# A change to a kernel

A Trainium2 kernel in raw Bass. Each change is traced through the code before it is run; then its result is given, and at the end why.

## The inputs

The reference program's inputs, by name, type and shape:

~~~text
x: float32 [6250, 256]
src: int32 [200000]
dst: int32 [200000]
L0_gnn_Wq: float32 [256, 256]
L0_gnn_bq: float32 [256]
L0_gnn_Wk: float32 [256, 256]
L0_gnn_bk: float32 [256]
L0_gnn_Wv: float32 [256, 256]
L0_gnn_bv: float32 [256]
L0_gnn_Wskip: float32 [256, 256]
L0_gnn_bskip: float32 [256]
L0_gnn_Wo: float32 [256, 256]
L0_gnn_bo: float32 [256]
L0_gnn_W1: float32 [256, 1024]
L0_gnn_b1: float32 [1024]
L0_gnn_W2: float32 [1024, 256]
L0_gnn_b2: float32 [256]
L0_gnn_g1: float32 [256]
L0_gnn_be1: float32 [256]
L0_gnn_g2: float32 [256]
L0_gnn_be2: float32 [256]
~~~

## The kernel

This version passes the check below. Parts that the changes do not touch are left out, as marked.

~~~python
import numpy as np
import concourse.bass as bass
from concourse import mybir
# ... lines 4 to 9 stand in the diff
DVE = mybir.EngineType.DVE
PE = mybir.EngineType.PE
P = 128
N, D, E = 6250, 256, 200000
H, HD, FF = 8, 32, 1024
HC = HD + 1
KC = D // P
FC = FF // P
NT = -(-N // P)
TAIL = N - (NT - 1) * P
J = 4
# ... lines 21 to 27 stand in the diff
BIG = 1e30
SCALE = float(1.0 / np.sqrt(HD))
NTAB = 3 * J
def at(start, count, size):
    return bass.ds(start * size, count * size)
def wait(eng, sem, n):
    if isinstance(n, int) and n <= 0:
        return
    eng.wait_ge(sem, n)
def hold(eng, sem, n, passed):
    if isinstance(n, int) and n <= 0:
        return
    eng.wait_ge(sem, n)
    eng.sem_inc(passed, 1)
def row_bcast(vec, n):
    return bass.AP(vec.tensor, 0, [[0, P], [1, n]])
def project(nc, x, w, kv_dram, Qs, ident, ident_ready):
    with ExitStack() as ctx:
        sb = lambda n, s, d=F32: ctx.enter_context(nc.sbuf_tensor(n, s, d))
        sem = lambda n: ctx.enter_context(nc.semaphore(n))
# ... lines 48 to 54 left out
        psX = ctx.enter_context(nc.psum_tensor("psX", [P, 2, 512], F32))
        psKV = ctx.enter_context(nc.psum_tensor("psKV", [P, 2, 512], F32))
        psQp = ctx.enter_context(nc.psum_tensor("psQp", [P, 2, 512], F32))
        w_in = sem("w_in")
        b_in = sem("b_in")
        x_in = [sem(f"x_in{s}") for s in range(4)]
        xt_ps = sem("xt_ps")
        xt_sb = sem("xt_sb")
        proj_ps = sem("proj_ps")
        q_done = sem("q_done")
        kv_sb = sem("kv_sb")
        kv_out = [sem(f"kv_out{s}") for s in range(4)]
# ... lines 67 to 73 left out
        with nc.Block() as block:
            @block.sync
            def _(sp):
                def load(t, s, n4):
                    wait(sp, xt_ps, t - 3)
                    last = isinstance(t, int) and t == NT - 1
                    rows = TAIL if last else P
                    sp.dma_start(xin[0:rows, s, :], x[bass.ds(t * P, rows), :]).then_inc(x_in[s], 16)
                tiles(sp, load)
            @block.tensor
            def _(pe):
                pe.wait_ge(ident_ready, 2)
                pe.wait_ge(w_in, 3 * 16)
                def step(t, s, n4):
                    n = (n4 // 4) * 16 + 16 if isinstance(n4, int) else n4 * 4 + 16
                    pe.wait_ge(x_in[s], n)
                    wait(pe, xt_sb, t - 1)
                    for c in range(KC):
                        last = nc.tensor.transpose(psX[:, s % 2, c * P:(c + 1) * P], xin[:, s, c * P:(c + 1) * P], ident[:])
                    last.then_inc(xt_ps, 1)
                    pe.wait_ge(xt_sb, t + 1)
                    wait(pe, q_done, t - 1)
                    for c in range(KC):
                        nc.tensor.matmul(psKV[:, s % 2, :], xT[:, s % 2, c, :], wkv[:, c, :], start=c == 0, stop=c == KC - 1)
                    for c in range(KC):
                        last = nc.tensor.matmul(psQp[:, s % 2, 0:D], xT[:, s % 2, c, :], wq[:, c, :], start=c == 0, stop=c == KC - 1)
                    last.then_inc(proj_ps, 1)
                tiles(pe, step)
            @block.scalar
            def _(act):
# ... lines 104 to 109 left out
                def store(t, s, n4):
                    rows = TAIL if isinstance(t, int) and t == NT - 1 else P
                    act.wait_ge(kv_sb, t + 1)
                    act.dma_start(kv_dram[bass.ds(t * P, rows), :], kvo[0:rows, s, :]).then_inc(kv_out[s], 16)
                def step(t, s, n4):
                    act.wait_ge(xt_ps, t + 1)
                    wait(act, proj_ps, t - 1)
                    nc.scalar.copy(xT[:, s % 2].rearrange("p c n -> p (c n)"), psX[:, s % 2, 0:KC * P]).then_inc(xt_sb, 1)
                    if isinstance(t, int) and t == 0:
                        return
                    store(t - 1, (s - 1) % 4, n4)
                tiles(act, step)
                store(NT - 1, (NT - 1) % 4, 0)
                for s in range(4):
                    act.wait_ge(kv_out[s], 16 * len(range(s, NT, 4)))
            @block.vector
            def _(dve):
                dve.wait_ge(b_in, 3 * 16)
                def step(t, s, n4):
                    dve.wait_ge(proj_ps, t + 1)
                    if isinstance(n4, int):
                        if n4:
                            dve.wait_ge(kv_out[s], (n4 // 4) * 16)
                    else:
                        dve.wait_ge(kv_out[s], n4 * 4)
                    nc.vector.tensor_tensor(kvo[:, s, :], psKV[:, s % 2, :], bkv[:], ALU.add).then_inc(kv_sb, 1)
# ... lines 136 to 142 stand in the diff
        padi = sb("padi", [1, 2, GE], I32)
        fl = sb("fl", [1, 2, NG], I32)
        flb = sb("flb", [1, 2, NG], I32)
        flf = sb("flf", [1, 2, NG])
        zrow = sb("zrow", [1, NG])
        cnt = sb("cnt", [1, NG])
# ... lines 149 to 154 stand in the diff
        blk128 = sb("blk128", [P, PC])
        grpi = sb("grpi", [P, PC], I32)
        blki = sb("blki", [P, PC], I32)
        rows = sb("rows", [P, 2, PC, GE], I32)
        dstf = sb("dstf", [P, GE])
        edge = sb("edge", [P, 4, GE])
# ... lines 161 to 166 stand in the diff
        bc_ps = sem("bc_ps")
        rows_in = sem("rows_in")
        grp_ready = sem("grp_ready")
        tq_out = sem("tq_out")
        tq_in = sem("tq_in")
        edge_ready = sem("edge_ready")
        tr_ps = sem("tr_ps")
        tr_sb = sem("tr_sb")
        with nc.Block() as block:
            @block.sync
            def _(sp):
                sp.dma_start(srcp[0:E].rearrange("(a b) -> a b", a=16), src.rearrange("(a b) -> a b", a=16)).then_inc(padded, 16)
                sp.dma_start(dstp[0:E].rearrange("(a b) -> a b", a=16), dst.rearrange("(a b) -> a b", a=16)).then_inc(padded, 16)
                sp.wait_ge(pad_set, 2)
                sp.dma_start(srcp[E:EP][None, :], padi[0:1, 0, 0:EP - E]).then_inc(padded, 16)
                sp.dma_start(dstp[E:EP][None, :], padi[0:1, 1, 0:EP - E]).then_inc(padded, 16)
                with nc.allow_non_contiguous_dma("one element a group"):
                    sp.dma_start(fl[0:1, 0, :], bass.AP(dst.tensor, 0, [[0, 1], [GE, NG]])).then_inc(fl_in, 16)
                    sp.dma_start(fl[0:1, 1, 0:NG - 1], bass.AP(dst.tensor, GE - 1, [[0, 1], [GE, NG - 1]])).then_inc(fl_in, 16)
                    sp.dma_start(fl[0:1, 1, NG - 1:NG], bass.AP(dst.tensor, E - 1, [[0, 1], [1, 1]])).then_inc(fl_in, 16)
# ... lines 187 to 193 stand in the diff
                k = [0]
                def link(ins):
                    k[0] += 1
                    ins.then_inc(v, 1)
                    dve.wait_ge(v, k[0])
# ... lines 199 to 202 left out
                link(nc.vector.tensor_scalar(flb[:], fl[:], 7, None, ALU.arith_shift_right))
                link(nc.vector.tensor_copy(flf[:], flb[:]))
                link(nc.vector.tensor_tensor(cnt[:], flf[:, 1, :], flf[:, 0, :], ALU.subtract))
                link(nc.vector.tensor_scalar(cnt[:], cnt[:], 1.0, None, ALU.add))
                link(nc.vector.tensor_tensor_scan(incl[:], zrow[:], cnt[:], 0.0, ALU.add, ALU.add))
# ... lines 208 to 220 stand in the diff
                link(nc.vector.tensor_scalar(blk128[:], blk[:], float(P), None, ALU.mult))
                link(nc.vector.tensor_scalar(blk[:], blk[:], float(NT - 1), None, ALU.min))
                nc.vector.tensor_copy(blki[:], blk[:]).then_inc(grp_ready, 1)
                for c in range(PC):
                    dve.wait_ge(rows_in, 32 * (c + 1))
                    link(nc.vector.tensor_copy(dstf[:], rows[:, 1, c, :]))
                    nc.vector.tensor_copy(edge[:, 3, :], rows[:, 0, c, :])
                    nc.vector.tensor_scalar(edge[:, 0, :], dstf[:], blk128[:, c:c + 1], None, ALU.subtract)
                    link(nc.vector.tensor_tensor(edge[:, 1, 0:GE - 1], dstf[:, 1:GE], dstf[:, 0:GE - 1], ALU.not_equal))
                    link(nc.vector.tensor_scalar(edge[:, 2, 1:GE], edge[:, 1, 0:GE - 1], -BIG, None, ALU.mult))
                    link(nc.vector.memset(edge[:, 1, P - 1:GE:P], 1.0))
# ... lines 232 to 245 stand in the diff
                    for k, lst in ((0, srcp), (1, dstp)):
                        if c or k:
                            pool.wait_ge(rows_in, 16 * (2 * c + k))
                        nc.gpsimd.indirect_dma_start(
                            rows[:, k, c, :], None, lst.rearrange("(a b) -> a b", b=GE),
                            bass.IndirectOffsetOnAxis(ap=grpi[:, c:c + 1], axis=0)).then_inc(rows_in, 16)
            @block.tensor
            def _(pe):
                pe.wait_ge(edge_ready, 1)
                for k in range(2):
                    last = nc.tensor.matmul(psB[:, k, 0:NG], ones[:], start[:, k, :], start=True, stop=True)
                last.then_inc(bc_ps, 1)
                for c in range(PC):
                    pe.wait_ge(edge_ready, 2 + c)
                    for a in range(4):
# ... lines 261 to 263 left out
                        for j in range(J):
                            last = nc.tensor.transpose(psT[:, a, j * P:(j + 1) * P], edge[:, a, j * P:(j + 1) * P], ident[:])
                        last.then_inc(tr_ps, 1)
def edges(nc, kv_dram, Qs, acc, mx, TAB, IDX, trow, ident, iota_row):
    with ExitStack() as ctx:
# ... lines 269 to 275 stand in the diff
        idx = sb("idx", [P, R, J], I32)
# ... lines 277 to 283 stand in the diff
        absent = sb("absent", [P, J])
        cand = sb("cand", [P, J, H])
        qmax = sb("qmax", [P, H])
        mnew = sb("mnew", [P, 2, H])
        md = sb("md", [P, R, H])
        arg = sb("arg", [P, 2, J * H])
        cf = sb("cf", [P, R, H])
        msg = sb("msg", [P, 2, J, H, HC])
        psQ = ps("psQ", [P, J * D])
        psHT = ps("psHT", [P, 512])
        psO = ps("psO", [P, 2, 512])
        psL = ps("psL", [P, 512])
        psM = ps("psM", [P, 512])
        psS = ps("psS", [P, 512])
        sLT = psL[0:J * H, 0:P]
        sMK = psM[0:J * H, 0:P]
# ... lines 300 to 510 stand in the diff
        sb = lambda n, s, d=F32: ctx.enter_context(nc.sbuf_tensor(n, s, d))
        ps = lambda n, s: ctx.enter_context(nc.psum_tensor(n, s, F32))
        sem = lambda n: ctx.enter_context(nc.semaphore(n))
        wsk = sb("wsk", [P, KC, D])
        wo = sb("wo", [P, KC, D])
# ... lines 516 to 542 left out
        w_in = sem("nw_in")
        x_in = [sem(f"nx_in{s}") for s in range(4)]
        out_done = [sem(f"out_done{s}") for s in range(2)]
        names = "xt_ps xt_sb skip_ps sa_ready sat_ps sat_sb wo_ps x1_ready x1t_ps x1t_sb h_ps h_sb f_ps stat sd_ready o_ready v eps_ok passed".split()
        S = {n: sem("n_" + n) for n in names}
        def tiles(eng, step, group=4):
# ... lines 549 to 554 left out
        with nc.Block() as block:
            @block.sync
            def _(sp):
                for t, d in ((wsk, "Wskip"), (wo, "Wo"), (w1, "W1")):
                    sp.dma_start(t[:], w[d].rearrange("(c p) n -> p c n", p=P)).then_inc(w_in, 16)
                sp.dma_start(w2[:], w["W2"].rearrange("(c p) n -> p c n", p=P)).then_inc(w_in, 16)
# ... lines 561 to 564 left out
                def load(t, s, n4):
                    wait(sp, S["o_ready"], t - 3)
                    r = TAIL if isinstance(t, int) and t == NT - 1 else P
                    sp.dma_start(xin[0:r, s, :], x[bass.ds(t * P, r), :]).then_inc(x_in[s], 16)
                tiles(sp, load)
            @block.tensor
            def _(pe):
                pe.wait_ge(w_in, 12 * 16)
                def turn(dst, src_, ready, n, out_):
                    pe.wait_ge(ready, n)
                    for c in range(KC):
                        last = nc.tensor.transpose(dst[:, c * P:(c + 1) * P], src_[:, c * P:(c + 1) * P], ident[:])
                    last.then_inc(out_, 1)
                def step(t, s, n4):
                    n = (n4 // 4) * 16 + 16 if isinstance(n4, int) else n4 * 4 + 16
                    turn(pX, xin[:, s, :], x_in[s], n, S["xt_ps"])
                    pe.wait_ge(S["xt_sb"], t + 1)
                    for c in range(KC):
                        last = nc.tensor.matmul(pS[:, 0:D], xT[:, c * P:(c + 1) * P], wsk[:, c, :], start=c == 0, stop=c == KC - 1)
                    last.then_inc(S["skip_ps"], 1)
                    turn(pA, sa[:], S["sa_ready"], t + 1, S["sat_ps"])
                    pe.wait_ge(S["sat_sb"], t + 1)
                    for c in range(KC):
                        last = nc.tensor.matmul(pB[:, 0:D], saT[:, c * P:(c + 1) * P], wo[:, c, :], start=c == 0, stop=c == KC - 1)
                    last.then_inc(S["wo_ps"], 1)
                    turn(pC, x1[:], S["x1_ready"], t + 1, S["x1t_ps"])
                    pe.wait_ge(S["x1t_sb"], t + 1)
                    for f in range(FC):
                        for c in range(KC):
                            last = nc.tensor.matmul(pH[:, f // 4, (f % 4) * P:(f % 4 + 1) * P], w1[:, c, f * P:(f + 1) * P], x1T[:, c * P:(c + 1) * P],
                                                    start=c == 0, stop=c == KC - 1)
                        if f % 4 == 3:
                            last.then_inc(S["h_ps"], 1)
                    for f in range(FC):
                        pe.wait_ge(S["h_sb"], t * FC + f + 1)
                        last = nc.tensor.matmul(pF[:, 0:D], hT[:, f, :], w2[:, f, :], start=f == 0, stop=f == FC - 1)
                    last.then_inc(S["f_ps"], 1)
                tiles(pe, step)
            @block.scalar
            def _(act):
# ... lines 605 to 609 left out
                def step(t, s, n4):
                    act.wait_ge(S["xt_ps"], t + 1)
                    nc.scalar.copy(xT[:], pX[:, 0:KC * P]).then_inc(S["xt_sb"], 1)
                    act.wait_ge(S["sat_ps"], t + 1)
                    nc.scalar.copy(saT[:], pA[:, 0:KC * P]).then_inc(S["sat_sb"], 1)
                    root(t * 3 + 1)
                    act.wait_ge(S["x1t_ps"], t + 1)
                    nc.scalar.copy(x1T[:], pC[:, 0:KC * P]).then_inc(S["x1t_sb"], 1)
                    for f in range(FC):
                        act.wait_ge(S["h_ps"], t * 2 + f // 4 + 1)
                        nc.scalar.activation(hT[:, f, :], pH[:, f // 4, (f % 4) * P:(f % 4 + 1) * P], ACT.Relu, bias=b1c[:, f:f + 1]).then_inc(S["h_sb"], 1)
                    root(t * 3 + 2)
                    root(t * 3 + 3)
                tiles(act, step)
            @block.gpsimd
            def _(pool):
                def step(t, s, n4):
                    pool.wait_ge(S["o_ready"], t + 1)
                    r = TAIL if isinstance(t, int) and t == NT - 1 else P
                    pool.dma_start(out[bass.ds(t * P, r), :], ob[0:r, s % 2, :]).then_inc(out_done[s % 2], 16)
# ... lines 630 to 633 left out
            def _(dve):
# ... lines 635 to 637 left out
                def step(t, s, n4):
                    k = [0]
                    def link(ins):
                        k[0] += 1
                        ins.then_inc(S["v"], 1)
                        dve.wait_ge(S["v"], t * PER + k[0])
                    def norm(n, out_, in_):
                        link(nc.vector.bn_stats(st[:], in_))
                        dve.sem_inc(S["passed"], 1)
# ... lines 647 to 650 left out
                    ac = acc[:, bass.ds(t, 1)].rearrange("p a h c -> p (a h) c")
# ... lines 652 to 657 left out
                    nc.vector.tensor_tensor(sa[:], att[:], pS[:, 0:D], ALU.add).then_inc(S["sa_ready"], 1)
# ... lines 659 to 663 left out
                    nc.vector.tensor_tensor(x1[:], x1[:], rows["be1"][:], ALU.add).then_inc(S["x1_ready"], 1)
# ... lines 665 to 672 left out
                    if isinstance(t, int):
                        wait(dve, out_done[s % 2], (t // 2) * 16)
# ... lines 675 to 678 left out
                tiles(dve, step)
def gnn_program(nc, x, src, dst, w, out):
    kv_dram = nc.dram_tensor("kv_table", (N, 2 * D), F32, kind="Internal").ap()
    srcp = nc.dram_tensor("src_padded", (EP,), I32, kind="Internal").ap()
    dstp = nc.dram_tensor("dst_padded", (EP,), I32, kind="Internal").ap()
    tq_dram = nc.dram_tensor("pair_block", (NP,), I32, kind="Internal").ap()
    with ExitStack() as ctx:
# ... lines 686 to 692 stand in the diff
        with ExitStack() as c2:
# ... lines 694 to 702 stand in the diff
                    nc.gpsimd.memset(ones[:], 1.0)
# ... lines 704 to 713 stand in the diff
def kernel(**inputs):
    import numpy as _np
    import concourse.bacc as _bacc
    from concourse import mybir as _mybir
# ... lines 718 to 720 left out
    for name in ["x", "src", "dst"] + ["L0_gnn_" + n for n in _W]:
# ... lines 722 to 728 left out
~~~

## The check

Each version is built for the chip and then run in the instruction-level simulator with its race detector on. The run must end, and the outputs must be finite and agree with the reference within bounds. A version can fail by a data race, a semaphore race, a deadlock, NaN or inf, wrong values, a read of memory that it has not written, or a refusal by the build. The simulator fills memory that was never written with NaN and refuses most reads of bytes that still belong to an earlier tile.

## Change 1, to the kernel above

~~~diff
--- before.py
+++ after.py
@@ -4,6 +4,8 @@
 from concourse.alu_op_type import AluOpType as ALU
 from contextlib import ExitStack
 F32 = mybir.dt.float32
+BF16 = mybir.dt.bfloat16
+I16 = mybir.dt.int16
 I32 = mybir.dt.int32
 ACT = mybir.ActivationFunctionType
 AX = mybir.AxisListType
@@ -21,7 +23,7 @@
 GE = J * P
 NG = -(-E // GE)
 EP = NG * GE
-NQ = -(-(NG + NT - 1) // 4) * 4
+NQ = NG + NT - 1
 PC = -(-NQ // P)
 NP = PC * P
 PAD_DST = 1 << 20
@@ -136,7 +138,7 @@
                     nc.vector.tensor_tensor(Qs[:, bass.ds(t, 1), :].rearrange("p a n -> p (a n)"), psQp[:, s % 2, 0:D], bq[:],
                                             ALU.add).then_inc(q_done, 1)
                 tiles(dve, step)
-def plan(nc, src, dst, srcp, dstp, tq_dram, TAB, IDX, trow, ident, ones, iota_row, pair_no):
+def plan(nc, src, dst, srcp, dstp, tq_dram, TAB, IDX, trow, ident, ones, pair_no):
     with ExitStack() as ctx:
         sb = lambda n, s, d=F32: ctx.enter_context(nc.sbuf_tensor(n, s, d))
         sem = lambda n: ctx.enter_context(nc.semaphore(n))
@@ -149,6 +151,7 @@
         incl = sb("incl", [1, NG])
         start = sb("start", [1, 2, NG])
         cmpb = sb("cmpb", [P, NG])
+        group_no = sb("group_no", [P, NG])
         grp = sb("grp", [P, PC])
         shift = sb("shift", [P, PC])
         blk = sb("blk", [P, PC])
@@ -161,6 +164,7 @@
         psB = ctx.enter_context(nc.psum_tensor("psB", [P, 2, 512], F32))
         psT = ctx.enter_context(nc.psum_tensor("psT", [P, 4, 512], F32))
         padded = sem("padded")
+        numbered = sem("numbered")
         pad_set = sem("pad_set")
         fl_in = sem("fl_in")
         v = sem("v")
@@ -187,7 +191,7 @@
                     sp.wait_ge(grp_ready, 2)
                     sp.dma_start(tq_dram.rearrange("(c p) -> p c", p=P), blki[:]).then_inc(tq_out, 16)
                 sp.wait_ge(tq_out, 16)
-                sp.dma_start(trow[0:1, 0:NP], tq_dram[None, :]).then_inc(tq_in, 16)
+                sp.dma_start(trow[0:1, :], tq_dram[None, 0:NQ]).then_inc(tq_in, 16)
                 sp.wait_ge(tq_in, 16)
             @block.vector
             def _(dve):
@@ -208,13 +212,14 @@
                 link(nc.vector.tensor_tensor(start[:, 0, :], incl[:], cnt[:], ALU.subtract))
                 nc.vector.tensor_tensor(start[:, 1, :], flf[:, 0, :], start[:, 0, :], ALU.subtract).then_inc(edge_ready, 1)
                 dve.wait_ge(bc_ps, 1)
+                dve.wait_ge(numbered, 1)
                 for c in range(PC):
                     link(nc.vector.tensor_scalar(cmpb[:], psB[:, 0, 0:NG], pair_no[:, c:c + 1], None, ALU.is_le))
                     link(nc.vector.tensor_reduce(grp[:, c:c + 1], cmpb[:], AX.X, ALU.add))
                 link(nc.vector.tensor_scalar(grp[:], grp[:], -1.0, None, ALU.add))
                 nc.vector.tensor_copy(grpi[:], grp[:]).then_inc(grp_ready, 1)
                 for c in range(PC):
-                    link(nc.vector.tensor_scalar(cmpb[:], iota_row[:, 0:NG], grp[:, c:c + 1], None, ALU.is_equal))
+                    link(nc.vector.tensor_scalar(cmpb[:], group_no[:], grp[:, c:c + 1], None, ALU.is_equal))
                     link(nc.vector.tensor_tensor(cmpb[:], psB[:, 1, 0:NG], cmpb[:], ALU.mult))
                     link(nc.vector.tensor_reduce(shift[:, c:c + 1], cmpb[:], AX.X, ALU.add))
                 link(nc.vector.tensor_tensor(blk[:], shift[:], pair_no[:], ALU.add))
@@ -232,14 +237,16 @@
                     nc.vector.memset(edge[:, 2, 0:GE:P], -BIG).then_inc(edge_ready, 1)
                     for a in range(4):
                         dve.wait_ge(tr_ps, c * 4 + a + 1)
-                        got = psT[:, a, :].rearrange("p (j g) -> p g j", j=J)
+                        to = min((c + 1) * P, NQ)
+                        got = psT[:, a, :].rearrange("p (j g) -> p g j", j=J)[:, 0:to - c * P, :]
                         if a < 3:
-                            out = TAB[:, c * P:(c + 1) * P, a * J:(a + 1) * J]
+                            out = TAB[:, c * P:to, a * J:(a + 1) * J]
                         else:
-                            out = IDX[:, c * P:(c + 1) * P, :]
+                            out = IDX[:, c * P:to, :]
                         nc.vector.tensor_copy(out, got).then_inc(tr_sb, 1)
             @block.gpsimd
             def _(pool):
+                nc.gpsimd.iota(group_no[:], [[1, NG]], base=0, channel_multiplier=0, allow_small_or_imprecise_dtypes=True).then_inc(numbered, 1)
                 pool.wait_ge(padded, 4 * 16)
                 pool.wait_ge(grp_ready, 1)
                 for c in range(PC):
@@ -269,7 +276,7 @@
         sb = lambda n, s, d=F32: ctx.enter_context(nc.sbuf_tensor(n, s, d))
         ps = lambda n, s: ctx.enter_context(nc.psum_tensor(n, s, F32))
         sem = lambda n: ctx.enter_context(nc.semaphore(n))
-        R = 4
+        R = 6
         kv = sb("kv", [P, R, J, 2 * D])
         cols = sb("cols", [P, R, 2 * J])
         brkb = sb("brkb", [P, R, J, H])
@@ -277,7 +284,7 @@
         oh = sb("oh", [P, R, J, P])
         ohT = sb("ohT", [P, R, J, P])
         prod = sb("prod", [P, J * D])
-        lg = sb("lg", [P, 2, J * H])
+        lg = sb("lg", [P, 3, J * H])
         msk = sb("msk", [J * H, 2, P])
         run = sb("run", [J * H, 2, P])
         last9 = sb("last9", [P, R, J, H + 1])
@@ -300,211 +307,209 @@
         sST = psS[:, 256:256 + J * H]
         sNM = psS[:, 288:288 + J * (H + 1)]
         sME = psS[:, 336:336 + J * H]
-        names = ("cols_ready idx_ready oh_ready oht_ps oht_sb q_half l_ready prod_a mask_ps mask_sb lt_ps scan_done st_ps sl_ready "
-                 "nmax_ps m_ready mexp_ps arg_ready p_ready c_ready msg_ready seg_ps acc_scaled acc_done absent_ok cand_ok qmax_ok mnew_ok passed").split()
+        names = ("cols_ready idx_ready sq_ready oh_ready oht_ps oht_sb q_half prod_half l_ready mask_ps mask_sb lt_ps scan_done st_ps sl_ready "
+                 "nmax_ps absent_ok cand_ok qmax_ok mnew_ok m_ready m_kept mexp_ps arg_ready p_ready c_ready msg_ready seg_ps acc_scaled acc_done passed").split()
         S = {n: sem(n) for n in names}
         kv_in = [sem(f"kv_in{s}") for s in range(R)]
         init = sem("init")
-        def steps(eng, step, lead, load=None):
-            for i in range(4):
-                step(i, i, load(i) if load else None)
-            with eng.Fori(4, NQ - 3, 4) as i:
+        FIRST, LEAD, LAG = 7, 4, 4
+        TURNS = (NQ - LEAD - FIRST) // R
+        def steps(eng, step, load=None):
+            for i in range(-LEAD, FIRST):
+                step(i, i, load(i) if load else None, 0, None)
+            with eng.Fori(0, TURNS) as turn:
+                i = eng.snap(turn * R + FIRST)
                 ts = load(i) if load else None
-                for s in range(4):
-                    step(i + s, s, ts)
-            for i in range(NQ, NQ + lead):
-                step(i, i % 4, load(i) if load else None)
+                for s in range(R):
+                    step(i + s, FIRST + s, ts, s, turn)
+            for i in range(FIRST + R * TURNS, NQ + LAG):
+                step(i, i, load(i) if load else None, 0, None)
         def has(i, k):
             return not isinstance(i, int) or 0 <= i + k < NQ
-        def group(i, slot):
-            return (i // 4 + 1) * 64 if isinstance(i, int) else (i - slot) * 16 + 64
+        def read_blocks(engine, i, first, n):
+            if isinstance(i, int):
+                ks = [k for k in range(first, first + n) if 0 <= i + k < NQ]
+                if not ks:
+                    return {}
+                _, ts = nc.values_load_multi_w_load_instructions(trow[0:1, i + ks[0]:i + ks[-1] + 1], engines=[engine], min_val=0, max_val=NT - 1)
+                return dict(zip(ks, ts))
+            _, ts = nc.values_load_multi_w_load_instructions(trow[0:1, bass.ds(i + first, n)], engines=[engine], min_val=0, max_val=NT - 1)
+            return {first + k: ts[k] for k in range(n)}
         with nc.Block() as block:
             @block.gpsimd
             def _(pool):
-                def step(i, s, _):
+                def step(i, s, ts, off, turn):
+                    if not has(i, 0):
+                        return
+                    s = s % R
                     hold(pool, S["idx_ready"], i + 1, S["passed"])
                     hold(pool, S["msg_ready"], i - R + 1, S["passed"])
                     for j in range(J):
                         nc.gpsimd.indirect_dma_start(
                             kv[:, s, j, :], None, kv_dram[:, :],
                             bass.IndirectOffsetOnAxis(ap=idx[:, s, j:j + 1], axis=0)).then_inc(kv_in[s], 16)
-                steps(pool, step, 0)
+                steps(pool, step)
             @block.scalar
             def _(act):
                 def columns(q, s):
+                    s = s % R
                     ent = TAB[:, bass.ds(q, 1), :]
+                    nc.scalar.copy(idx[:, s, :], IDX[:, bass.ds(q, 1), :].rearrange("p a n -> p (a n)")).then_inc(S["idx_ready"], 1)
                     nc.scalar.copy(cols[:, s, :], ent[:, :, 0:2 * J].rearrange("p a n -> p (a n)"))
                     nc.scalar.copy(last9[:, s, :, H:H + 1], ent[:, :, J:2 * J].rearrange("p a n -> p n a"))
                     nc.scalar.copy(brkb[:, s], ent[:, :, 2 * J:3 * J].rearrange("p a n -> p n a").to_broadcast([P, J, H])).then_inc(S["cols_ready"], 1)
-                    nc.scalar.copy(idx[:, s, :], IDX[:, bass.ds(q, 1), :].rearrange("p a n -> p (a n)")).then_inc(S["idx_ready"], 1)
-                def step(i, s, _):
+                def onehot(q, s):
+                    s = s % R
+                    act.wait_ge(S["cols_ready"], q + 1)
+                    wait(act, S["seg_ps"], q - R + 1)
+                    for j in range(J):
+                        last = nc.scalar.activation(oh[:, s, j, :], iota_row[:], ACT.Square, bias=cols[:, s, j:j + 1], scale=-1.0)
+                    last.then_inc(S["sq_ready"], 1)
+                    act.wait_ge(S["sq_ready"], q + 1)
+                    nc.scalar.activation(oh[:, s], oh[:, s], ACT.Relu, bias=1.0, scale=-1.0).then_inc(S["oh_ready"], 1)
+                def step(i, s, ts, off, turn):
+                    if has(i, 1):
+                        act.wait_ge(S["oht_ps"], i + 2)
+                        wait(act, S["mexp_ps"], i + 2 - R)
+                        nc.scalar.copy(ohT[:, (s + 1) % R], psHT[:].rearrange("p (j n) -> p j n", j=J)).then_inc(S["oht_sb"], 1)
                     if has(i, 0):
                         act.wait_ge(S["mask_ps"], i + 1)
                         wait(act, S["scan_done"], i - 1)
                         nc.scalar.copy(msk[:, s % 2, :], sMK).then_inc(S["mask_sb"], 1)
-                    if has(i, 1):
-                        act.wait_ge(S["oht_ps"], i + 2)
-                        nc.scalar.copy(ohT[:, (s + 1) % 4].rearrange("p j n -> p (j n)"), psHT[:]).then_inc(S["oht_sb"], 1)
-                    if has(i, -1):
-                        act.wait_ge(S["m_ready"], i)
-                        nc.scalar.activation(cf[:, (s - 1) % 4, :], md[:, (s - 1) % 4, :], ACT.Exp, scale=SCALE).then_inc(S["c_ready"], 1)
-                        act.wait_ge(S["arg_ready"], i)
-                        wait(act, S["seg_ps"], i - 2)
-                        nc.scalar.activation(msg[:, (s - 1) % 2, :, :, HD:HC], arg[:, (s - 1) % 2, :].rearrange("p (j h a) -> p j h a", j=J, a=1),
+                    if has(i, -2):
+                        act.wait_ge(S["m_ready"], i - 1)
+                        nc.scalar.activation(cf[:, (s - 2) % R, :], md[:, (s - 2) % R, :], ACT.Exp, scale=SCALE).then_inc(S["c_ready"], 1)
+                    if has(i, 4):
+                        wait(act, S["nmax_ps"], i - 1)
+                        columns(i + 4, s + 4)
+                    if has(i, 2):
+                        onehot(i + 2, s + 2)
+                    if has(i, -2):
+                        act.wait_ge(S["arg_ready"], i - 1)
+                        wait(act, S["seg_ps"], i - 3)
+                        nc.scalar.activation(msg[:, s % 2, :, :, HD:HC], arg[:, s % 2, :].rearrange("p (j h a) -> p j h a", j=J, a=1),
                                              ACT.Exp, scale=SCALE).then_inc(S["p_ready"], 1)
-                    if has(i, 3) and has(i, -1):
-                        columns(i + 3, (s + 3) % 4)
                 act.wait_ge(init, 1)
-                for q in range(3):
-                    columns(q, q)
-                act.wait_ge(S["oht_ps"], 1)
-                nc.scalar.copy(ohT[:, 0].rearrange("p j n -> p (j n)"), psHT[:]).then_inc(S["oht_sb"], 1)
-                columns(3, 3)
-                steps(act, step, 1)
+                steps(act, step)
             @block.tensor
             def _(pe):
-                def onehot_T(q, s):
-                    pe.wait_ge(S["oh_ready"], q + 1)
-                    wait(pe, S["oht_sb"], q)
-                    for j in range(J):
-                        last = nc.tensor.transpose(psHT[:, j * P:(j + 1) * P], oh[:, s, j, :], ident[:])
-                    last.then_inc(S["oht_ps"], 1)
                 def expand_q(q, s, t, half):
                     if half == 0:
                         pe.wait_ge(S["oht_sb"], q + 1)
-                    wait(pe, S["prod_a"], 2 * q - 1 + half)
+                    wait(pe, S["prod_half"], 2 * q - 1 + half)
                     for j in (2 * half, 2 * half + 1):
-                        last = nc.tensor.matmul(psQ[:, j * D:(j + 1) * D], ohT[:, s, j, :],
+                        last = nc.tensor.matmul(psQ[:, j * D:(j + 1) * D], ohT[:, s % R, j, :],
                                                 Qs[:, bass.ds(t, 1), :].rearrange("p a n -> p (a n)"), start=True, stop=True)
                     last.then_inc(S["q_half"], 1)
-                def load(i):
-                    _, ts = nc.values_load_multi_w_load_instructions(trow[0:1, bass.ds(i + 1, 4)] if not isinstance(i, int) else trow[0:1, i + 1:i + 5],
-                                                                     engines=[PE], min_val=0, max_val=NT - 1)
-                    return ts
-                def step(i, s, ts):
-                    t = None if ts is None else ts[s if not isinstance(i, int) else 0]
-                    p, s1, s2 = (s - 1) % 4, (s + 1) % 4, (s - 2) % 4
+                def step(i, s, ts, off, turn):
+                    t = ts.get(off + 1)
                     if has(i, -1):
                         pe.wait_ge(S["l_ready"], i)
-                        nc.tensor.transpose(sLT, lg[:, p % 2, :], ident[:]).then_inc(S["lt_ps"], 1)
+                        nc.tensor.transpose(sLT, lg[:, (s - 1) % 3, :], ident[:]).then_inc(S["lt_ps"], 1)
                     if has(i, 0):
+                        pe.wait_ge(S["cols_ready"], i + 1)
                         wait(pe, S["mask_sb"], i)
-                        nc.tensor.matmul(sMK, brkb[:, s].rearrange("p j h -> p (j h)"), ident[:], start=True, stop=True).then_inc(S["mask_ps"], 1)
+                        nc.tensor.transpose(sMK, brkb[:, s % R].rearrange("p j h -> p (j h)"), ident[:]).then_inc(S["mask_ps"], 1)
                     if has(i, 1):
-                        onehot_T(i + 1, s1)
+                        pe.wait_ge(S["oh_ready"], i + 2)
+                        wait(pe, S["oht_sb"], i + 1)
+                        for j in range(J):
+                            last = nc.tensor.transpose(psHT[:, j * P:(j + 1) * P], oh[:, (s + 1) % R, j, :], ident[:])
+                        last.then_inc(S["oht_ps"], 1)
+                    if has(i, -4):
+                        pe.wait_ge(S["msg_ready"], i - 3)
+                        wait(pe, S["acc_done"], i - 5)
+                        for j in range(J):
+                            last = nc.tensor.matmul(psO[:, s % 2, 0:H * HC], oh[:, (s - 4) % R, j, :], msg[:, s % 2, j].rearrange("p h c -> p (h c)"),
+                                                    start=j == 0, stop=j == J - 1)
+                        last.then_inc(S["seg_ps"], 1)
                     if has(i, -1):
                         hold(pe, S["scan_done"], i, S["passed"])
-                        nc.tensor.transpose(sST, run[:, p % 2, :], ident[0:J * H, 0:J * H]).then_inc(S["st_ps"], 1)
+                        wait(pe, S["arg_ready"], i - 2)
+                        nc.tensor.transpose(sST, run[:, (s - 1) % 2, :], ident[0:J * H, 0:J * H]).then_inc(S["st_ps"], 1)
                     if has(i, 1):
-                        expand_q(i + 1, s1, t, 0)
+                        expand_q(i + 1, s + 1, t, 0)
                     if has(i, -1):
                         pe.wait_ge(S["sl_ready"], i)
                         for j in range(J):
-                            last = nc.tensor.matmul(sNM[:, j * (H + 1):(j + 1) * (H + 1)], oh[:, p, j, :], last9[:, p, j, :], start=True, stop=True)
+                            last = nc.tensor.matmul(sNM[:, j * (H + 1):(j + 1) * (H + 1)], oh[:, (s - 1) % R, j, :], last9[:, (s - 1) % R, j, :], start=True, stop=True)
                         last.then_inc(S["nmax_ps"], 1)
                     if has(i, 1):
-                        expand_q(i + 1, s1, t, 1)
-                    if has(i, -1):
-                        pe.wait_ge(S["m_ready"], i)
+                        expand_q(i + 1, s + 1, t, 1)
+                    if has(i, -2):
+                        pe.wait_ge(S["m_ready"], i - 1)
                         for j in range(J):
-                            last = nc.tensor.matmul(sME[:, j * H:(j + 1) * H], ohT[:, p, j, :], mnew[:, p % 2, :], start=True, stop=True)
+                            last = nc.tensor.matmul(sME[:, j * H:(j + 1) * H], ohT[:, (s - 2) % R, j, :], mnew[:, s % 2, :], start=True, stop=True)
                         last.then_inc(S["mexp_ps"], 1)
-                    if has(i, -2):
-                        pe.wait_ge(S["msg_ready"], i - 1)
-                        wait(pe, S["acc_done"], i - 3)
-                        for j in range(J):
-                            last = nc.tensor.matmul(psO[:, s2 % 2, 0:H * HC], oh[:, s2, j, :], msg[:, s2 % 2, j].rearrange("p h c -> p (h c)"),
-                                                    start=j == 0, stop=j == J - 1)
-                        last.then_inc(S["seg_ps"], 1)
-                onehot_T(0, 0)
-                _, t0 = nc.values_load_multi_w_load_instructions(trow[0:1, 0:1], engines=[PE], min_val=0, max_val=NT - 1)
-                expand_q(0, 0, t0[0], 0)
-                expand_q(0, 0, t0[0], 1)
-                steps(pe, step, 2, load)
+                steps(pe, step, lambda i: read_blocks(PE, i, 1, R))
             @block.vector
             def _(dve):
-                def onehot(q, s):
-                    dve.wait_ge(S["cols_ready"], q + 1)
-                    wait(dve, S["seg_ps"], q - 3)
-                    for j in range(J):
-                        last = nc.vector.tensor_scalar(oh[:, s, j, :], iota_row[:, 0:P], cols[:, s, j:j + 1], None, ALU.is_equal)
-                    last.then_inc(S["oh_ready"], 1)
-                def load(i):
-                    if isinstance(i, int):
-                        lo = max(i - 3, 0)
-                        n = min(i, NQ + 3) - lo + 1
-                        _, ts = nc.values_load_multi_w_load_instructions(trow[0:1, lo:lo + 4], engines=[DVE], min_val=0, max_val=NT - 1)
-                        return {k - i: ts[k - lo] for k in range(lo, i) if k < NQ}
-                    _, ts = nc.values_load_multi_w_load_instructions(trow[0:1, bass.ds(i - 3, 6)], engines=[DVE], min_val=0, max_val=NT - 1)
-                    return {k - 3: ts[k] for k in range(6)}
-                def step(i, s, ts):
-                    off = 0 if isinstance(i, int) else s
-                    p, s1, s2, s3 = (s - 1) % 4, (s + 1) % 4, (s - 2) % 4, (s - 3) % 4
+                def logits_half(i, s, half):
+                    dve.wait_ge(S["q_half"], i * 2 + 1 + half)
+                    cs, js = slice(2 * half * D, (2 * half + 2) * D), slice(2 * half, 2 * half + 2)
+                    nc.vector.tensor_tensor(prod[:, cs].rearrange("p (j n) -> p j n", j=2), psQ[:, cs].rearrange("p (j n) -> p j n", j=2),
+                                            kv[:, s % R, js, 0:D], ALU.mult).then_inc(S["prod_half"], 1)
+                def message_half(s3, half):
+                    js = slice(2 * half, 2 * half + 2)
+                    return nc.vector.tensor_tensor(msg[:, s3 % 2, js, :, 0:HD], kv[:, s3 % R, js, D:2 * D].rearrange("p j (h c) -> p j h c", h=H),
+                                                   msg[:, s3 % 2, js, :, HD:HC].to_broadcast([P, 2, H, HD]), ALU.mult)
+                def step(i, s, ts, off, turn):
                     if has(i, 0):
-                        dve.wait_ge(kv_in[s], group(i, s))
-                        dve.wait_ge(S["q_half"], i * 2 + 1)
+                        dve.wait_ge(kv_in[s % R], (s // R + 1) * J * 16 if turn is None else turn * (J * 16) + (s // R + 1) * J * 16)
                         wait(dve, S["l_ready"], i)
-                        nc.vector.tensor_tensor(prod[:, 0:2 * D].rearrange("p (j n) -> p j n", j=2), psQ[:, 0:2 * D].rearrange("p (j n) -> p j n", j=2),
-                                                kv[:, s, 0:2, 0:D], ALU.mult).then_inc(S["prod_a"], 1)
+                        logits_half(i, s, 0)
                     if has(i, -1):
                         dve.wait_ge(S["lt_ps"], i)
                         dve.wait_ge(S["mask_sb"], i)
-                        nc.vector.tensor_tensor_scan(run[:, p % 2, :], msk[:, p % 2, :], sLT, -BIG, ALU.add, ALU.max).then_inc(S["scan_done"], 1)
+                        nc.vector.tensor_tensor_scan(run[:, (s - 1) % 2, :], msk[:, (s - 1) % 2, :], sLT, -BIG, ALU.add, ALU.max).then_inc(S["scan_done"], 1)
                     if has(i, 0):
-                        dve.wait_ge(S["q_half"], i * 2 + 2)
-                        nc.vector.tensor_tensor(prod[:, 2 * D:4 * D].rearrange("p (j n) -> p j n", j=2), psQ[:, 2 * D:4 * D].rearrange("p (j n) -> p j n", j=2),
-                                                kv[:, s, 2:4, 0:D], ALU.mult).then_inc(S["prod_a"], 1)
-                    if has(i, 1):
-                        onehot(i + 1, s1)
+                        logits_half(i, s, 1)
+                    if has(i, -2):
+                        node_maxima(i, s, ts[off - 2])
+                    if has(i, 0):
+                        dve.wait_ge(S["prod_half"], i * 2 + 2)
+                        nc.vector.tensor_reduce(lg[:, s % 3, :], prod[:].rearrange("p (g c) -> p g c", c=HD), AX.X, ALU.add).then_inc(S["l_ready"], 1)
                     if has(i, -1):
                         dve.wait_ge(S["st_ps"], i)
-                        nc.vector.tensor_tensor(last9[:, p, :, 0:H], sST.rearrange("p (j h) -> p j h", j=J),
-                                                cols[:, p, J:2 * J].rearrange("p (j a) -> p j a", a=1).to_broadcast([P, J, H]), ALU.mult).then_inc(S["sl_ready"], 1)
-                    if has(i, 0):
-                        dve.wait_ge(S["prod_a"], i * 2 + 2)
-                        nc.vector.tensor_reduce(lg[:, s % 2, :], prod[:].rearrange("p (g c) -> p g c", c=HD), AX.X, ALU.add).then_inc(S["l_ready"], 1)
-                    if has(i, -1):
-                        t = ts[off - 1]
-                        mcur = mx[:, bass.ds(t, 1), :].rearrange("p a h -> p (a h)")
-                        dve.wait_ge(S["nmax_ps"], i)
-                        nm = sNM.rearrange("p (j h) -> p j h", j=J)
-                        nc.vector.tensor_scalar(absent[:].rearrange("p (j a) -> p j a", a=1), nm[:, :, H:H + 1], BIG, -BIG, ALU.mult, ALU.add).then_inc(S["absent_ok"], 1)
-                        dve.wait_ge(S["absent_ok"], i)
-                        nc.vector.tensor_tensor(cand[:], nm[:, :, 0:H], absent[:].rearrange("p (j a) -> p j a", a=1).to_broadcast([P, J, H]), ALU.add).then_inc(S["cand_ok"], 1)
-                        dve.wait_ge(S["cand_ok"], i)
-                        nc.vector.tensor_reduce(qmax[:], cand[:].rearrange("p j h -> p h j"), AX.X, ALU.max).then_inc(S["qmax_ok"], 1)
-                        dve.wait_ge(S["qmax_ok"], i)
-                        nc.vector.tensor_tensor(mnew[:, p % 2, :], mcur, qmax[:], ALU.max).then_inc(S["mnew_ok"], 1)
-                        dve.wait_ge(S["mnew_ok"], i)
-                        nc.vector.tensor_tensor(md[:, p, :], mcur, mnew[:, p % 2, :], ALU.subtract).then_inc(S["m_ready"], 1)
-                        dve.wait_ge(S["m_ready"], i)
-                        nc.vector.tensor_tensor(mcur, mnew[:, p % 2, :], mnew[:, p % 2, :], ALU.max)
+                        nc.vector.tensor_tensor(last9[:, (s - 1) % R, :, 0:H], sST.rearrange("p (j h) -> p j h", j=J),
+                                                cols[:, (s - 1) % R, J:2 * J].rearrange("p (j a) -> p j a", a=1).to_broadcast([P, J, H]), ALU.mult).then_inc(S["sl_ready"], 1)
+                    if has(i, -3):
+                        dve.wait_ge(S["p_ready"], i - 2)
+                        m = message_half(s - 3, 0)
                     if has(i, -2):
-                        dve.wait_ge(S["p_ready"], i - 1)
-                        for half in (0, 1):
-                            js = slice(2 * half, 2 * half + 2)
-                            m = nc.vector.tensor_tensor(msg[:, s2 % 2, js, :, 0:HD], kv[:, s2, js, D:2 * D].rearrange("p j (h c) -> p j h c", h=H),
-                                                        msg[:, s2 % 2, js, :, HD:HC].to_broadcast([P, 2, H, HD]), ALU.mult)
-                            if half == 0 and has(i, -1):
-                                dve.wait_ge(S["mexp_ps"], i)
-                                nc.vector.tensor_tensor(arg[:, p % 2, :], lg[:, p % 2, :], sME, ALU.subtract).then_inc(S["arg_ready"], 1)
-                        m.then_inc(S["msg_ready"], 1)
-                    elif has(i, -1):
-                        dve.wait_ge(S["mexp_ps"], i)
-                        nc.vector.tensor_tensor(arg[:, p % 2, :], lg[:, p % 2, :], sME, ALU.subtract).then_inc(S["arg_ready"], 1)
+                        dve.wait_ge(S["mexp_ps"], i - 1)
+                        nc.vector.tensor_tensor(arg[:, s % 2, :], lg[:, (s - 2) % 3, :], sME, ALU.subtract).then_inc(S["arg_ready"], 1)
                     if has(i, -3):
-                        ac = acc[:, bass.ds(ts[off - 3], 1)].rearrange("p a h c -> p (a h) c")
-                        dve.wait_ge(S["c_ready"], i - 2)
-                        wait(dve, S["acc_done"], i - 3)
-                        nc.vector.tensor_tensor(ac, ac, cf[:, s3, :].rearrange("p (h a) -> p h a", a=1).to_broadcast([P, H, HC]), ALU.mult).then_inc(S["acc_scaled"], 1)
-                        dve.wait_ge(S["acc_scaled"], i - 2)
-                        dve.wait_ge(S["seg_ps"], i - 2)
-                        nc.vector.tensor_tensor(ac, ac, psO[:, s3 % 2, 0:H * HC].rearrange("p (h c) -> p h c", h=H), ALU.add).then_inc(S["acc_done"], 1)
+                        message_half(s - 3, 1).then_inc(S["msg_ready"], 1)
+                    if has(i, -4):
+                        ac = acc[:, bass.ds(ts[off - 4], 1)].rearrange("p a h c -> p (a h) c")
+                        dve.wait_ge(S["c_ready"], i - 3)
+                        wait(dve, S["acc_done"], i - 4)
+                        nc.vector.tensor_tensor(ac, ac, cf[:, (s - 4) % R, :].rearrange("p (h a) -> p h a", a=1).to_broadcast([P, H, HC]), ALU.mult).then_inc(S["acc_scaled"], 1)
+                        dve.wait_ge(S["acc_scaled"], i - 3)
+                        dve.wait_ge(S["seg_ps"], i - 3)
+                        nc.vector.tensor_tensor(ac, ac, psO[:, s % 2, 0:H * HC].rearrange("p (h c) -> p h c", h=H), ALU.add).then_inc(S["acc_done"], 1)
+                def node_maxima(i, s, t):
+                    q = i - 2
+                    mcur = mx[:, bass.ds(t, 1), :].rearrange("p a h -> p (a h)")
+                    dve.wait_ge(S["nmax_ps"], q + 1)
+                    nm = sNM.rearrange("p (j h) -> p j h", j=J)
+                    nc.vector.tensor_scalar(absent[:].rearrange("p (j a) -> p j a", a=1), nm[:, :, H:H + 1], BIG, -BIG, ALU.mult, ALU.add).then_inc(S["absent_ok"], 1)
+                    dve.wait_ge(S["absent_ok"], q + 1)
+                    nc.vector.tensor_tensor(cand[:], nm[:, :, 0:H], absent[:].rearrange("p (j a) -> p j a", a=1).to_broadcast([P, J, H]), ALU.add).then_inc(S["cand_ok"], 1)
+                    dve.wait_ge(S["cand_ok"], q + 1)
+                    nc.vector.tensor_reduce(qmax[:], cand[:].rearrange("p j h -> p h j"), AX.X, ALU.max).then_inc(S["qmax_ok"], 1)
+                    dve.wait_ge(S["qmax_ok"], q + 1)
+                    wait(dve, S["m_kept"], q)
+                    nc.vector.tensor_tensor(mnew[:, s % 2, :], mcur, qmax[:], ALU.max).then_inc(S["mnew_ok"], 1)
+                    dve.wait_ge(S["mnew_ok"], q + 1)
+                    nc.vector.tensor_tensor(md[:, (s - 2) % R, :], mcur, mnew[:, s % 2, :], ALU.subtract).then_inc(S["m_ready"], 1)
+                    dve.wait_ge(S["m_ready"], q + 1)
+                    nc.vector.tensor_tensor(mcur, mnew[:, s % 2, :], mnew[:, s % 2, :], ALU.max).then_inc(S["m_kept"], 1)
                 nc.vector.memset(acc[:].rearrange("p a h c -> p (a h c)"), 0.0)
                 nc.vector.memset(mx[:], -BIG).then_inc(init, 1)
                 dve.wait_ge(init, 1)
-                onehot(0, 0)
-                steps(dve, step, 3, load)
+                steps(dve, step, lambda i: read_blocks(DVE, i, -4, R + 2))
                 dve.wait_ge(S["acc_done"], NQ)
 def nodes(nc, x, w, out, acc, ident):
     with ExitStack() as ctx:
@@ -686,7 +691,7 @@
         sb = lambda n, s, d=F32: ctx.enter_context(nc.sbuf_tensor(n, s, d))
         ident = sb("ident", [P, P])
         ones = sb("ones", [1, P])
-        iota_row = sb("iota_row", [P, 512])
+        iota_row = sb("iota_row", [P, P])
         pair_no = sb("pair_no", [P, PC])
         acc = sb("acc", [P, NT, H, HC])
         ready = ctx.enter_context(nc.semaphore("const_ready"))
@@ -694,9 +699,9 @@
             sb2 = lambda n, s, d=F32: c2.enter_context(nc.sbuf_tensor(n, s, d))
             Qs = sb2("Qs", [P, NT, D])
             mx = sb2("mx", [P, NT, H])
-            TAB = sb2("TAB", [P, NP, NTAB])
-            IDX = sb2("IDX", [P, NP, J], I32)
-            trow = sb2("trow", [1, NP], I32)
+            TAB = sb2("TAB", [P, NQ, NTAB], BF16)
+            IDX = sb2("IDX", [P, NQ, J], I16)
+            trow = sb2("trow", [1, NQ], I32)
             with nc.Block() as block:
                 @block.gpsimd
                 def _(pool):
@@ -704,10 +709,10 @@
                     nc.gpsimd.memset(ident[:], 0.0).then_inc(ready, 1)
                     pool.wait_ge(ready, 1)
                     nc.gpsimd.affine_select(ident[:], ident[:], [[-1, P]], ALU.not_equal, 1.0, base=0, channel_multiplier=1).then_inc(ready, 1)
-                    nc.gpsimd.iota(iota_row[:], [[1, 512]], base=0, channel_multiplier=0, allow_small_or_imprecise_dtypes=True)
+                    nc.gpsimd.iota(iota_row[:], [[1, P]], base=0, channel_multiplier=0, allow_small_or_imprecise_dtypes=True)
                     nc.gpsimd.iota(pair_no[:], [[P, PC]], base=0, channel_multiplier=1, allow_small_or_imprecise_dtypes=True)
             project(nc, x, w, kv_dram, Qs, ident, ready)
-            plan(nc, src, dst, srcp, dstp, tq_dram, TAB, IDX, trow, ident, ones, iota_row, pair_no)
+            plan(nc, src, dst, srcp, dstp, tq_dram, TAB, IDX, trow, ident, ones, pair_no)
             edges(nc, kv_dram, Qs, acc, mx, TAB, IDX, trow, ident, iota_row)
         nodes(nc, x, w, out, acc, ident)
 _W = ["Wq", "bq", "Wk", "bk", "Wv", "bv", "Wskip", "bskip", "Wo", "bo", "W1", "b1", "W2", "b2", "g1", "be1", "g2", "be2"]
~~~

### Trace

1. Hunks in order.
- BF16 and I16 names are added.
- `NQ = NG + NT - 1`, no rounding to 4.
- `plan` loses `iota_row` and gains `group_no` and semaphore `numbered`. `trow` is loaded with NQ entries; TAB and IDX copies are clipped at NQ.
- `edges`: `R` 4 to 6 (kv, cols, brkb, idx, oh, ohT, last9, md, cf), `lg` three slots, new semaphores `sq_ready`, `prod_half`, `m_kept`.
- `steps` gets lead-in, turns and lag. One-hots move from VectorE to ScalarE. Node maxima, arg, message and accumulation move one step later. PE order changes; `psS` is still shared by `sST`, `sNM`, `sME`.
- `iota_row` shrinks to [P, P]; TAB becomes BF16, IDX I16, trow NQ.

2. Constants. NT = 49, NG = 391, NQ = 439, PC = 4, NP = 512. The pair count is at most 391 + 48 = 439, because the dst blocks of sorted groups advance 48 times in all. In the last chunk `to` = 439, so 55 entries are written, and TAB, IDX and trow cover 0..438.

3. Loop bounds. TURNS = (439 - 4 - 7)//6 = 71. The dynamic loop covers i = 7..432, the tail 433..442, the lead -4..6. At the last turn the base is 427: DVE reads trow 423..430 and PE 428..433, all inside. `columns(i + 4)` reaches 436. The passed slot `FIRST + s` agrees with i modulo 6, 3 and 2, since each turn adds 6. At i = 442 pair 438 is accumulated, so `dve.wait_ge(S["acc_done"], NQ)` is met.

4. Space, in bytes per partition. Constants and acc: 512 + 512 + 512 + 16 + 51744 = 53296. Qs, mx, TAB, IDX, trow: 50176 + 1568 + 10536 + 3512 + 1756 = 67548. `edges`: kv 49152, cols 192, brkb 768, idx 96, oh and ohT 24576, prod 4096, lg 384, msk and run 2048, last9 864, absent to mnew 240, md 192, arg 256, cf 192, msg 8448, giving 91504. The total is 212348 against about 212,800. That leaves about 450 bytes; rounding each tensor to 32 bytes costs about 68. It fits narrowly. PSUM: psQ 2, psHT 1, psO 2, psL, psM, psS 1 each, eight banks.

5. Does BF16 spoil TAB? Node offsets 0..127 are exact; integers beyond 256 round to values still outside 0..127, negatives stay nonzero. Flags are 0/1 and -BIG only needs its size. IDX holds sources below 6250, within I16; the pad value of src is set in left-out lines.

6. New one-hot: `ACT.Square` of cols - iota, then `Relu` of 1 - d². It gives 1 at d = 0 and 0 otherwise. The in-place Relu waits `sq_ready` q + 1, and the bias read waits `cols_ready` q + 1. The Trainium skill's ScalarE page allows scale and bias as immediates, so 1.0 is legal. `group_no` is written by the pool before `numbered`, on which DVE waits.

7. Slot reuse. `columns(q)` waits `nmax_ps` q - 5, hence pair q - 6 has passed its gather, last9 and nmax. `onehot(q)` waits `seg_ps` q - 5, the last reader of that oh slot. ohT waits `mexp_ps` i - 4 for pair i - 5. kv slots wait `msg_ready` i - 5. The kv_in count for i = 7 + 6t + k is 64(t + (7 + k)//6 + 1), equal to 64(i//6 + 1). In lg, pair i overwrites i - 3, whose transpose was seen through `lt_ps` and whose arg was one step earlier. msg is guarded by `seg_ps` i - 3 on ScalarE and, through `p_ready`, on DVE.

8. Deadlock question, step i. PE: lT needs `l_ready` i from DVE step i-1; seg needs `msg_ready` i - 3 from DVE step i-1; sST needs `scan_done` i; nmax needs `sl_ready` i; mexp needs `m_ready` i - 1. DVE: scan needs lT, node maxima need nmax of PE step i-1, last9 needs sST, arg needs mexp, which PE issues after nmax. ScalarE's onehot for i + 2 needs seg of PE step i, and PE needs that one-hot only in step i+1. At i = -1, `expand_q(0)` waits `oht_sb` 1, supplied by ScalarE step -1 after onehot(0) in step -2. No cycle appears.

9. Bank `psS` holds three regions: sST at 256..287, sNM at 288..323, sME at 336..367. The Trainium skill's PSUM page says two engines in the same bank and quadrant collide even at disjoint columns, and that guarding must go by bank. Who orders PE's writes against DVE's reads here?
 - `sNM` write of pair i-1 waits `sl_ready` i, which follows node maxima of i - 2 and the sST read: ordered.
 - `sME` write of pair i-2 waits `m_ready` i - 1, after the sNM reads: ordered.
 - `sST` write of pair i-1 in PE step i waits `scan_done` i and `arg_ready` i - 2. The second covers the sME read of pair i-3.

10. That leaves the sNM read of pair i-2. In DVE step i the sequence is `logits_half(i, s, 0)`, scan (increments `scan_done` to i), `logits_half(i, s, 1)`, then `node_maxima`, which reads `nm` for `absent` and `cand`. Take i = 20. DVE finishes the scan of pair 19, `scan_done` = 20, and PE may issue `nc.tensor.transpose(sST, run[:, 1, :], ...)`. DVE goes on to the second half, for which `q_half` 42 came from PE step 19, then waits `nmax_ps` 19, also from PE step 19, and reads sNM of pair 18. The transpose thus waits on something before those reads, and the reads wait on something before the transpose. `m_ready` 19 is waited on only later, at mexp.

11. Is there an indirect edge? PE before sST in step 20 waits `l_ready` 20, `mask_sb` 20, `oh_ready` 22, `msg_ready` 17, all produced without node maxima of DVE step 20. `oh_ready` 22 comes from ScalarE step 19, which waited `m_ready` 18, the maxima of pair 17. None covers pair 18. In the old order the maxima of pair i-1 sat after its own sST and before the next scan, so `scan_done` ordered them; moving them one step later removed that. The bytes are disjoint, so values survive, and on usual timing the transposes and seg matmuls ahead of sST may delay it past the reads. Order by bank is nevertheless absent.

12. Other banks: psQ halves are each one bank under `prod_half`; psO alternates banks under `acc_done`; psHT, psL and psM are each fenced by `oht_sb`, the scan before `l_ready`, and `mask_sb`. All closed.

13. Weighing: arithmetic, space, slots and progress hold. The one open place is PE's sST transpose against DVE's sNM reads in `psS`, unordered from the first full steps. It would be met as a bank conflict if the detector judges by bank and order; if it judges by bytes or actual overlap, the version would pass. The forecast is the race, with real doubt.

Verdict before the run: it fails with a data race (chance of passing: 45 in 100).

### Result

The version failed with a data race.

~~~text
PsumBankConflict: PSUM bank conflict (core 0): DVE READ(psS) and the earlier PE WRITE(psS) both use PSUM bank 7, partitions 0-31, and nothing orders them: the earlier instruction is PE instruction #399 and engine DVE is only synchronized with PE instructions through #393.
Prior Instruction I-2094 :  PE Matmult out=[dt.float32@psS_set+256:[[512, 128], [1, 32]]] in=[dt.float32@ident_set:[[128, 32], [1, 32]], dt.float32@run_set+128:[[256, 32], [1, 128]]] start_tensor_calc=True stop_tensor_calc=True is_transpose=True tile_size=(32, 128) tile_position=(0, 0)  update:S[st_ps]++1
Current Instruction I-3548 : DVE TensorScalarPtr wait:S[nmax_ps]>=1 out=[dt.float32@absent_set:[[4, 128], [1, 4]]] in=[dt.float32@psS_set+296:[[512, 128], [9, 4]], 1000000000000000000000000000000, -1000000000000000000000000000000] op0=AluOpType.mult reverse0=False op1=AluOpType.add reverse1=False apply_transpose=False is_tensor_scalar_addr=False is_scalar_tensor_tensor=False is_tensor_tensor_scan=False negate_second_output=False  update:S[absent_ok]++1
~~~

## Trying a fix

Step 10 found it. I-2094 is PE's `sST` transpose of pair 1, issued in step 2; I-3548 is DVE's `absent` read of pair 0's `sNM`, behind `nmax_ps` >= 1. Both use bank 7. PE must wait for pair i-2's maxima; `m_ready` i - 1 follows both `sNM` reads.

~~~diff
--- before.py
+++ after.py
@@ -427,4 +427,5 @@
                         hold(pe, S["scan_done"], i, S["passed"])
                         wait(pe, S["arg_ready"], i - 2)
+                        wait(pe, S["m_ready"], i - 1)
                         nc.tensor.transpose(sST, run[:, (s - 1) % 2, :], ident[0:J * H, 0:J * H]).then_inc(S["st_ps"], 1)
                     if has(i, 1):
~~~

The `sST` transpose now follows both `sNM` reads. No cycle arises: before the maxima in step i, DVE needs only `lt_ps` i, issued earlier in PE step i, and `q_half` and `nmax_ps` counts from PE step i-1. At i = 1 the count is 0 and is skipped; at i = NQ it is 438, which is reached. No space is added. The first report may hide a further conflict or wrong values, but the other banks and slots recount as ordered. Chance of passing: 85 in 100.

The patched version passed the check.

The run confirms that waiting for `m_ready` i - 1 orders the `sST` transpose after both `sNM` reads; the patched version was not run on a chip. It cures the fault and gives up overlap of that transpose with the node maxima, the `mnew` and `md` operations included. The forecast's "DVE needs only" is false: DVE also waits for `kv_in`, `l_ready` i, `mask_sb` i and `m_kept`, and none of them needs this transpose.

## Why change 1 failed

The deciding rule is order by PSUM bank and quadrant, which comes from the message and the Trainium skill's PSUM page; disjoint columns do not lift it. In the passing kernel before the change, the maxima of pair i - 2 preceded the scan of pair i - 1, so `hold(pe, S["scan_done"], i, S["passed"])` covered both `sNM` reads. By that page a chip is exposed too: an overlap raises `PSUM_COLLISION` and can return wrong data. Whether they overlap in time was not run.

The trace in hindsight. The forecast before the first run was right, and steps 10 and 11 decided it. The conflict showed at i = 2, which matches "unordered from the first full steps" in step 13, and the patched version passed with that one order added.

One clause is false: step 11's "The bytes are disjoint, so values survive". By the PSUM page colliding reads mostly return wrong data on the chip at disjoint columns too.

Step 13's doubt is settled: the checker judged by bank and order, although the columns are disjoint. The build accepted the space that step 4 counted. The source pad value in step 5 rested on left-out lines; the patched version's pass shows no fault there.

To carry over. When a software pipeline delays a read of a PSUM bank that several small results share, check for every later PE write into the same bank and quadrant that some wait orders it after the moved read, even where the columns are disjoint.
